# A change to a kernel

A Trainium2 kernel in raw Bass. Each change is traced through the code before it is run; then its result is given, and at the end why.

## The inputs

From the reference program:

~~~python
kernel_name = 'mk_macaron_d1_jaxref_r8_ae3534'
_drawn_inputs = setup_inputs
def setup_inputs(seed: int=0):
    np.random.seed(seed)
    _w = jnp.asarray
    def _L0_attn_setup():
        import jax, jax.numpy as jnp
        import numpy as np
        import math
        DIM = 128
        NUM_HEADS = 16
        HEAD_DIM = DIM // NUM_HEADS
        BATCH = 4
        SEQ = 512
        def _feature_map(x, R):
            x = x / math.sqrt(HEAD_DIM)
            proj = jnp.einsum('bhnd,dm->bhnm', x, R)
            sq_norm = jnp.sum(x * x, axis=-1, keepdims=True)
            return jnp.exp(proj - 0.5 * sq_norm)
        key = jax.random.key(seed)
        ks = jax.random.split(key, 10)
        s = 1.0 / math.sqrt(DIM)
        return {'x': jax.random.normal(ks[0], (BATCH, SEQ, DIM), dtype=jnp.float32), 'Wq': jax.random.normal(ks[1], (DIM, DIM), dtype=jnp.float32) * s, 'bq': jax.random.normal(ks[2], (DIM,), dtype=jnp.float32) * 0.01, 'Wk': jax.random.normal(ks[3], (DIM, DIM), dtype=jnp.float32) * s, 'bk': jax.random.normal(ks[4], (DIM,), dtype=jnp.float32) * 0.01, 'Wv': jax.random.normal(ks[5], (DIM, DIM), dtype=jnp.float32) * s, 'bv': jax.random.normal(ks[6], (DIM,), dtype=jnp.float32) * 0.01, 'Wo': jax.random.normal(ks[7], (DIM, DIM), dtype=jnp.float32) * s, 'bo': jax.random.normal(ks[8], (DIM,), dtype=jnp.float32) * 0.01, 'R': jax.random.normal(ks[9], (HEAD_DIM, HEAD_DIM), dtype=jnp.float32) * 0.4}
    _L0_attn_in = _L0_attn_setup()
    def _L0_ffn_setup():
        import jax, jax.numpy as jnp
        import numpy as np
        LORA_DIM = 16
        LORA_TOKEN_INDEX = 1
        B, S, D, H = (4, 256, 128, 512)
        key = jax.random.key(seed)
        ks = jax.random.split(key, 6)
        x = jax.random.normal(ks[0], (B, S, D), dtype=jnp.float32)
        W1 = jax.random.normal(ks[1], (H, D), dtype=jnp.float32) * 0.02
        b1 = jnp.zeros((H,), dtype=jnp.float32)
        W2 = jax.random.normal(ks[2], (D, H), dtype=jnp.float32) * 0.02
        b2 = jnp.zeros((D,), dtype=jnp.float32)
        scale = jnp.asarray(0.001, dtype=jnp.float32)
        return {'x': x, 'W1': W1, 'b1': b1, 'W2': W2, 'b2': b2, 'scale': scale}
    _L0_ffn_in = _L0_ffn_setup()
    _d = {'L0_attn_x': _L0_attn_in['x'], 'L0_attn_Wq': _L0_attn_in['Wq'], 'L0_attn_bq': _L0_attn_in['bq'], 'L0_attn_Wk': _L0_attn_in['Wk'], 'L0_attn_bk': _L0_attn_in['bk'], 'L0_attn_Wv': _L0_attn_in['Wv'], 'L0_attn_bv': _L0_attn_in['bv'], 'L0_attn_Wo': _L0_attn_in['Wo'], 'L0_attn_bo': _L0_attn_in['bo'], 'L0_attn_R': _L0_attn_in['R'], 'L0_ffn_W1': _L0_ffn_in['W1'], 'L0_ffn_b1': _L0_ffn_in['b1'], 'L0_ffn_W2': _L0_ffn_in['W2'], 'L0_ffn_b2': _L0_ffn_in['b2'], 'L0_ffn_scale': _L0_ffn_in['scale']}
    _x0 = _d['L0_attn_x']
    _d['L0_attn_x'] = jax.random.normal(jax.random.fold_in(jax.random.key(seed), 1), (4, 1024, 128), dtype=_x0.dtype)
    del _x0
    return _d
def setup_inputs(seed=0):
    import zlib
    import numpy as np
    out = dict(_drawn_inputs(seed))
    spreads = {'L0_ffn_b1': (0.0, 0.1), 'L0_ffn_b2': (0.0, 0.1)}
    factors = {'L0_attn_bq': 37.169, 'L0_attn_bk': 8.0, 'L0_attn_bo': 200.0, 'L0_ffn_W1': 2.736}
    for name, (base, spread) in spreads.items():
        noise = np.random.default_rng([zlib.crc32(name.encode()), seed]).standard_normal(out[name].shape)
        drawn = base * np.exp(spread * noise) if base else spread * noise
        out[name] = jnp.asarray(drawn.astype(out[name].dtype))
    for name, factor in factors.items():
        out[name] = (out[name] * factor).astype(out[name].dtype)
    return out
~~~

## The kernel

This version passes the check below. Parts that the changes do not touch are left out, as marked.

~~~python
import numpy as np
from contextlib import ExitStack
import concourse.bass as bass
from concourse import mybir
ALU = mybir.AluOpType
ACT = mybir.ActivationFunctionType
AX = mybir.AxisListType
F32 = mybir.dt.float32
F32R = mybir.dt.float32r
P = 128
D = 128
H = 512
NB, SEQ = 4, 1024
HEADS, HD = 16, 8
TOK = 512
NT = TOK // P
CHUNKS = NB * SEQ // TOK
PER_B = SEQ // TOK
HB = H // P
LORA = 4
LN_EPS, Z_EPS = 1e-5, 1e-8
FC = 2 * CHUNKS
def plan(engine):
    yield "load", 0
    yield "stats", 0
    yield "norm", 0
    yield "rows", 0
    yield "stats", 1
    yield "turn", 0
    yield "norm", 1
# ... lines 31 to 36 stand in the diff
            if f == CHUNKS + 1:
                yield "mix", (NB - 1, 0)
            if k < CHUNKS - 1:
                yield "turn", f + 1
            if k < CHUNKS - 2:
                yield "stats", f + 2
            yield "up", (f, 0)
            if f == CHUNKS + 1:
                yield "mix", (NB - 1, 1)
            if f < CHUNKS and f >= 2:
                yield "astats", f - 2
            yield "up", (f, 1)
            if f == CHUNKS + 1:
                yield "mix", (NB - 1, 2)
            if f < CHUNKS and f >= 3:
                yield "aturn", f - 3
            if k < CHUNKS - 2:
                yield "norm", f + 2
                if k % PER_B == 0:
# ... lines 56 to 61 stand in the diff
                yield "down", (f - 1, 0)
            if f == CHUNKS:
                yield "qturn", CHUNKS - 1
            if f == CHUNKS + 1:
                yield "mix", (NB - 1, 3)
            yield "up", (f, 2)
            if k % PER_B == 1 and k < CHUNKS - 1:
                yield "w1", (f + 1) // PER_B
                yield "w2", (f + 1) // PER_B
            yield "up", (f, 3)
            if f < CHUNKS and f >= 2:
                yield "anorm", f - 2
            if k > 0:
                yield "down", (f - 1, 1)
                yield "down", (f - 1, 2)
                yield "down", (f - 1, 3)
            if f == CHUNKS + 1:
                yield "o", CHUNKS - 2
                yield "o", CHUNKS - 1
            if f == FC - 1:
                for n in range(NT):
                    yield "down", (f, n)
        else:
            a = s - CHUNKS
            b = a // PER_B - 1
            mixing = a % PER_B == 1 and a >= 3
            if a in (CHUNKS - 3, CHUNKS - 2):
                yield "stats", a + 3
            if a < 2:
                yield "astats", a + CHUNKS - 2
            yield "qk", (a, 0)
            yield "qk", (a, 1)
# ... lines 94 to 98 left out
            if a > 0:
                yield "exp", (a - 1, 1)
                yield "z", a - 1
            if a in (CHUNKS - 3, CHUNKS - 2):
                yield "norm", a + 3
                if a == CHUNKS - 3:
                    yield "rows", NB
            if a == 0:
                for m in range(NT):
                    yield "down", (CHUNKS - 1, m)
            yield "qk", (a, 2)
# ... lines 110 to 113 left out
            yield "qk", (a, 3)
# ... lines 115 to 117 left out
            yield "exp", (a, 0)
# ... lines 119 to 128 left out
                yield "turn", CHUNKS
            if a == CHUNKS - 1:
                yield "w1", NB
                yield "w2", NB
                yield "exp", (a, 1)
                yield "z", a
def stats(dve, i, x, bst, mv, veps, s_bst, s_mv, s_veps, s_rstd, s_xn):
    if i >= 2:
        dve.wait_ge(s_rstd, i - 1)
        dve.wait_ge(s_xn, i - 1)
    for n in range(NT):
        ins = dve.bn_stats(bst[:, i % 2, n], x[:, n])
    ins.then_inc(s_bst, 1)
    dve.wait_ge(s_bst, i + 1)
    for n in range(NT):
        ins = dve.bn_aggr(mv[:, i % 2, n], bst[:, i % 2, n])
    ins.then_inc(s_mv, 1)
    dve.wait_ge(s_mv, i + 1)
    dve.tensor_scalar(veps[:, i % 2], mv[:, i % 2, :, 1], LN_EPS, None, ALU.add).then_inc(s_veps, 1)
def build(nc, x, w1t_in, w2t_in, wa_in, cols_in, rows_in, r_in, out, token_rows):
    ctx = ExitStack()
    with ctx:
        def sb(name, shape, dt=F32):
            return ctx.enter_context(nc.sbuf_tensor(name, shape, dt))
        def sem(name):
            return ctx.enter_context(nc.semaphore(name))
        X = sb("X", [P, 3 * CHUNKS, NT, D])
        bst = sb("bst", [P, 2, NT, 6])
        mv = sb("mv", [P, 2, NT, 2])
# ... lines 158 to 163 stand in the diff
        abst = sb("abst", [P, 2, NT, 6])
# ... lines 165 to 172 stand in the diff
        w1t = sb("w1t", [P, H])
        w2n = sb("w2n", [P, HB, D])
        w2t = sb("w2t", [P, HB, D])
        ev = sb("ev", [P, 2 * LORA, D])
        od = sb("od", [P, 2 * LORA])
        scl = sb("scl", [P, 2 * LORA])
        w1r = sb("w1r", [P, LORA, D])
        w1h = sb("w1h", [P, 2, H], F32R)
# ... lines 181 to 201 stand in the diff
        qk = sb("qk", [P, 2, NT, 2, P])
        zs = sb("zs", [P, 2, NT * HEADS])
# ... lines 204 to 212 stand in the diff
        def bank(name):
            return ctx.enter_context(nc.psum_tensor(name, [P, TOK], F32))
        ps_t = bank("ps_t")
        quad = ctx.enter_context(nc.psum_tensor("quad", [P, NT, TOK], F32))
        ps_h = [quad[:, 0], quad[:, 1]]
        ps_y = [quad[:, 2], quad[:, 3]]
        ps_g, ps_r, ps_m = bank("ps_g"), bank("ps_r"), bank("ps_m")
# ... lines 220 to 243 stand in the diff
            return flat[c * TOK:(c + 1) * TOK, :].rearrange("(n p) d -> p n d", p=P)
        def wait(eng, s, n):
            if n > 0:
                eng.wait_ge(s, n)
        def xslot(f):
            return f if f < CHUNKS else f + CHUNKS
        def halves(p, which):
            return quad[:, 2 * p:2 * p + 2, :].rearrange("p n (k w d) -> p w (n k) d", k=2, w=2)[:, which]
        def flat(t):
            return t.rearrange("p n d -> p (n d)")
        def heads(t):
            return t.rearrange("p n (h d) -> p n h d", h=HEADS)
        block = ctx.enter_context(nc.Block())
        @block.sync
        def _(sp):
            sp.dma_start(X[:, 0], chunk_of(x, 0)).then_inc(ld_x[0], 16)
            sp.dma_start(rows[:], rows_in.partition_broadcast(P)).then_inc(ld_rows, 16)
            sp.dma_start(X[:, 1], chunk_of(x, 1)).then_inc(ld_x[1], 16)
            sp.dma_start(wa[:], wa_in).then_inc(ld_wa, 16)
            sp.dma_start(X[:, 2], chunk_of(x, 2)).then_inc(ld_x[2], 16)
            for stage, i in plan("sp"):
                if stage == "rows":
# ... lines 266 to 272 stand in the diff
                    if i == 0:
                        for c in range(3, CHUNKS):
# ... lines 275 to 283 stand in the diff
            pool.memset(ident[:], 0.0).then_inc(k_zero, 1)
# ... lines 285 to 296 stand in the diff
                               pattern=[[-HD, HEADS], [0, HD]], channel_multiplier=1).then_inc(k_bd1, 1)
# ... lines 298 to 304 stand in the diff
                    if i == 0:
                        pool.wait_ge(k_exp, 1)
                    wait(pool, s_xn, i - 1)
                    pool.tensor_tensor(rstd[:, i % 2], veps[:, i % 2], mhalf[:], ALU.pow).then_inc(s_rstd, 1)
                if stage == "astats":
                    pool.wait_ge(a_veps, i + 1)
                    wait(pool, a_xn, i - 1)
                    pool.tensor_tensor(arstd[:, i % 2], aveps[:, i % 2], mhalf[:], ALU.pow).then_inc(a_rstd, 1)
                if stage == "norm":
                    pool.wait_ge(s_xn, i + 1)
                    if i == 0:
                        pool.wait_ge(k_b2h, 1)
                    pool.tensor_tensor(X[:, xslot(i)], X[:, xslot(i)], b2h[:].unsqueeze(1).to_broadcast([P, NT, D]),
                                       ALU.add).then_inc(s_xb, 1)
                if stage == "anorm":
                    pool.wait_ge(a_xn, i + 1)
                    pool.tensor_tensor(X[:, CHUNKS + i], X[:, CHUNKS + i],
                                       rows[:, D:2 * D].unsqueeze(1).to_broadcast([P, NT, D]), ALU.add).then_inc(a_xb, 1)
                if stage == "w2":
                    pool.wait_ge(s_ev, 16 * (i + 1))
                    pool.wait_ge(s_od, i + 1)
                    wait(pool, s_w2, i)
                    pool.tensor_tensor(w2m[:], ev[:, LORA:2 * LORA],
                                       od[:, LORA:2 * LORA].unsqueeze(2).to_broadcast([P, LORA, D]),
                                       ALU.mult).then_inc(s_w2m, 1)
                    pool.wait_ge(s_w2m, i + 1)
                    if i == 0:
                        pool.wait_ge(k_w2t, 1)
                    wait(pool, s_d, NT * PER_B * (i - 1))
                    pool.tensor_tensor(w2e[:, i % 2], flat(w2m[:]).rearrange("p (o k) -> p k o", k=HB),
                                       w2t[:], ALU.add).then_inc(s_w2, 1)
                if stage == "z":
                    pool.wait_ge(s_zr, i + 1)
                    wait(pool, s_qt, i - 1)
                    pool.tensor_tensor(heads(qn[:, i % 2]), heads(qk[:, i % 2, :, 0, :]),
                                       zr[:].unsqueeze(3).to_broadcast([P, NT, HEADS, HD]),
                                       ALU.mult).then_inc(s_qn, 1)
        @block.scalar
        def _(act):
            act.dma_start(w1t[:], w1t_in).then_inc(ld_w1, 16)
# ... lines 345 to 357 stand in the diff
                    act.activation(xh[:, i % 2], ps_t[:], ACT.Copy).then_inc(s_hi, 1)
                if stage == "aturn":
                    act.wait_ge(a_xt, i + 1)
                    act.activation(xah[:, i], ps_m[:], ACT.Copy).then_inc(a_hi, 1)
# ... lines 362 to 368 stand in the diff
                    f, j = i
                    act.wait_ge(s_u, HB * f + j + 1)
                    if j == 0:
                        wait(act, s_d, NT * (f - 1))
                        if f == 0:
                            act.wait_ge(ld_cols, 16)
                    act.activation(gl[:, f % 2, j], ps_h[j % 2], ACT.Gelu, bias=cols[:, j:j + 1]).then_inc(s_gelu, 1)
                if stage == "feat":
                    a, p = i
                    act.wait_ge(s_qk, NT * a + 2 * p + 2)
                    wait(act, s_red, 2 * a + p - 1)
                    act.activation(sq[:, p], halves(p, 0), ACT.Square, scale=0.25).then_inc(s_sq, 1)
                if stage == "exp":
                    a, p = i
                    act.wait_ge(s_sub, 2 * a + p + 1)
                    if p == 0:
                        wait(act, s_g, a - 1)
                        wait(act, s_qn, a - 1)
                    act.activation(qk[:, a % 2, 2 * p:2 * p + 2].rearrange("p n k d -> p (n k) d"), ex[:, p],
                                   ACT.Exp).then_inc(s_exp, 1)
                if stage == "qturn":
                    act.wait_ge(s_qt, i + 1)
                    wait(act, s_o, i - 3)
                    act.activation(qt[:, i % 4], ps_r[:], ACT.Copy).then_inc(s_qte, 1)
# ... lines 393 to 426 stand in the diff
                    else:
                        dve.wait_ge(s_x2, i - CHUNKS + 1)
                    stats(dve, i, X[:, xslot(i)], bst, mv, veps, s_bst, s_mv, s_veps, s_rstd, s_xn)
                if stage == "norm":
                    dve.wait_ge(s_rstd, i + 1)
                    wait(dve, s_xt, i - 1)
                    wait(dve, s_rows, 16 * (i // PER_B))
                    for n in range(NT):
                        ins = dve.tensor_scalar(xn[:, i % 2, n], X[:, xslot(i), n], mv[:, i % 2, n, 0:1],
                                                rstd[:, i % 2, n:n + 1], ALU.subtract, ALU.mult)
                    ins.then_inc(s_xn, 1)
# ... lines 438 to 444 stand in the diff
                    dve.wait_ge(s_x1, i + 1)
                    stats(dve, i, X[:, CHUNKS + i], abst, amv, aveps, a_bst, a_mv, a_veps, a_rstd, a_xn)
# ... lines 447 to 454 stand in the diff
                    dve.tensor_tensor(xl[:, i % 2], ps_t[:], xh[:, i % 2].bitcast(F32), ALU.subtract).then_inc(s_lo, 1)
                    if i % PER_B == 0:
                        w = i // PER_B
# ... lines 458 to 490 stand in the diff
                    dve.tensor_reduce(s8[:, p], sq[:, p].rearrange("p u (h d) -> p (u h) d", h=HEADS),
                                      AX.X, ALU.add).then_inc(s_red, 1)
                    dve.wait_ge(s_red, 2 * a + p + 1)
                    wait(dve, s_exp, 2 * a + p - 1)
                    dve.tensor_tensor(heads(ex[:, p]), heads(halves(p, 1)),
                                      s8[:, p].rearrange("p (u h) -> p u h", u=4).unsqueeze(3).to_broadcast([P, 4, HEADS, HD]),
                                      ALU.subtract).then_inc(s_sub, 1)
                if stage == "z":
                    dve.wait_ge(s_exp, 2 * i + 2)
                    dve.tensor_reduce(zs[:, 0], heads(qk[:, i % 2, :, 0, :]), AX.X, ALU.add).then_inc(s_zs, 1)
                    dve.wait_ge(s_zs, i + 1)
                    dve.tensor_scalar(zs[:, 1], zs[:, 0], Z_EPS, None, ALU.add).then_inc(s_ze, 1)
                    dve.wait_ge(s_ze, i + 1)
                    wait(dve, s_qn, i)
                    dve.reciprocal(flat(zr[:]), zs[:, 1]).then_inc(s_zr, 1)
                if stage == "mix":
                    b, k = i
                    if k == 0:
                        dve.wait_ge(m_gtp, b + 1)
# ... lines 510 to 519 stand in the diff
                    if k == 3:
                        dve.wait_ge(m_mp, b + 1)
                        wait(dve, s_o, PER_B * b)
                        dve.tensor_copy(mo[:], ps_m[:, 3 * D:4 * D]).then_inc(m_mo, 1)
                if stage == "o":
                    dve.wait_ge(s_o, i + 1)
                    dve.wait_ge(a_xb, i + 1)
                    dve.tensor_tensor(flat(X[:, 2 * CHUNKS + i]), ps_o[i][:], flat(X[:, CHUNKS + i]),
                                      ALU.add).then_inc(s_x2, 1)
# ... lines 529 to 547 stand in the diff
                        pe.wait_ge(k_id, 1)
                    wait(pe, s_lo, i)
                    wait(pe, s_od, (i + 1) // PER_B)
                    if i == CHUNKS:
                        pe.wait_ge(s_x2, CHUNKS - 4)
# ... lines 553 to 571 stand in the diff
                    pe.matmul(ps_h[j % 2], w1h[:, w, blk], xl[:, f % 2], start=False, stop=False)
                    pe.matmul(ps_h[j % 2], w1l[:, w, blk], xh[:, f % 2], start=False, stop=True).then_inc(s_u, 1)
                if stage == "down":
                    f, n = i
                    if n == 0:
                        pe.wait_ge(s_gelu, HB * (f + 1))
# ... lines 578 to 585 stand in the diff
                    a, n = i
                    if n == 0:
                        pe.wait_ge(a_lo, a + 1)
# ... lines 589 to 596 stand in the diff
                        wait(pe, s_sub, 2 * a + n // 2 - 1)
                    to = quad[:, n]
# ... lines 599 to 606 stand in the diff
                    for n in range(NT):
                        ins = pe.transpose(ps_r[:, n * P:(n + 1) * P], qn[:, i % 2, n], ident[:])
                    ins.then_inc(s_qt, 1)
                if stage == "gram":
# ... lines 611 to 621 stand in the diff
                    b, k = i
                    if k == 0:
                        pe.wait_ge(m_gs, b + 1)
# ... lines 625 to 634 stand in the diff
                    if k == 3:
                        pe.wait_ge(m_kt, b + 1)
                        pe.matmul(ps_m[:, 3 * D:4 * D], kvt[:], wa[:, 3], start=True, stop=True).then_inc(m_mp, 1)
                if stage == "o":
                    pe.wait_ge(m_mo, i // PER_B + 1)
                    pe.wait_ge(s_qte, i + 1)
                    wait(pe, s_x2, i)
                    for n in range(NT):
                        ins = pe.matmul(ps_o[i][:, n * P:(n + 1) * P], qt[:, i % 4, n * P:(n + 1) * P], mo[:],
                                        start=True, stop=True)
                    ins.then_inc(s_o, 1)
def kernel(**inputs):
    import numpy as _np
    import concourse.bacc as _bacc
    from concourse import mybir as _mybir
    from concourse.bass_utils import run_bass_kernel_spmd as _run
    x, wq, bq, wk, bk, wv, bv, wo, bo, r = [_np.asarray(inputs["L0_attn_" + n]) for n in (
        "x", "Wq", "bq", "Wk", "bk", "Wv", "bv", "Wo", "bo", "R")]
    w1, b1, w2, b2, scale = [_np.asarray(inputs["L0_ffn_" + n]) for n in ("W1", "b1", "W2", "b2", "scale")]
    laid_out = {
# ... lines 655 to 663 stand in the diff
    arrays, args = {}, []
    for name, a in laid_out.items():
        a = _np.ascontiguousarray(a)
        arrays[f"in_{name}_dram"] = a
        args.append(nc.dram_tensor(f"in_{name}_dram", a.shape, _mybir.dt.from_np(a.dtype), kind="ExternalInput").ap())
    args.append(nc.dram_tensor("out_0_dram", (NB, SEQ, D), _mybir.dt.float32, kind="ExternalOutput").ap())
    args.append(nc.dram_tensor("token_rows", (2 * NB, 4 * LORA, D), _mybir.dt.float32, kind="Internal").ap())
    build(nc, *args)
    result = _run(nc, [arrays], core_ids=[0])
    return result.results[0]["out_0_dram"]
~~~

## The check

Each version is built for the chip and then run in the instruction-level simulator with its race detector on. The run must end, and the outputs must be finite and agree with the reference within bounds. A version can fail by a data race, a semaphore race, a deadlock, NaN or inf, wrong values, a read of memory that it has not written, or a refusal by the build. The simulator fills memory that was never written with NaN and refuses most reads of bytes that still belong to an earlier tile.

## Change 1, to the kernel above

~~~diff
--- before.py
+++ after.py
@@ -31,6 +31,7 @@
     yield "w1", 0
     yield "w2", 0
     for s in range(3 * CHUNKS):
+        yield "step", s
         if s < CHUNKS or s >= 2 * CHUNKS:
             f = s if s < CHUNKS else s - CHUNKS
             k = f % CHUNKS
@@ -56,6 +57,7 @@
                     yield "rows", (f + 2) // PER_B
             if f == 0:
                 yield "constants", 0
+                yield "split weights", 0
             if f == CHUNKS:
                 yield "gram", CHUNKS - 1
             if k > 0:
@@ -158,6 +160,7 @@
         veps = sb("veps", [P, 2, NT])
         rstd = sb("rstd", [P, 2, NT])
         mhalf = sb("mhalf", [P, NT])
+        table = sb("table", [P, 1])
         xn = sb("xn", [P, 2, NT, D])
         xh = sb("xh", [P, 2, TOK], F32R)
         xl = sb("xl", [P, 2, TOK], F32R)
@@ -165,8 +168,9 @@
         amv = sb("amv", [P, 2, NT, 2])
         aveps = sb("aveps", [P, 2, NT])
         arstd = sb("arstd", [P, 2, NT])
+        amr = sb("amr", [P, 2, NT])
         anmr = sb("anmr", [P, 2, NT])
-        xa = sb("xa", [P, CHUNKS, NT, D + 2])
+        xa = sb("xa", [P, CHUNKS, NT, D])
         xah = sb("xah", [P, CHUNKS, TOK], F32R)
         xal = sb("xal", [P, CHUNKS, TOK], F32R)
         gl = sb("gl", [P, 2, HB, TOK])
@@ -181,21 +185,21 @@
         w1l = sb("w1l", [P, 2, H], F32R)
         w2m = sb("w2m", [P, LORA, D])
         w2e = sb("w2e", [P, 2, HB, D])
-        cols = sb("cols", [P, HB + 4])
-        rows = sb("rows", [P, 3 * D + 1])
+        cols = sb("cols", [P, HB + 3])
+        rows = sb("rows", [P, 2 * D + 1])
         b2h = sb("b2h", [P, D])
         ident = sb("ident", [P, P])
         bd = sb("bd", [P, HEADS, HD])
         rrep = sb("rrep", [P, HD])
-        rbd = sb("rbd", [P, P])
-        wa = sb("wa", [P, 6, D])
-        war = sb("war", [P, 2, 2, D])
+        irbd = sb("irbd", [P, 2, P])
+        wa = sb("wa", [P, 4, D])
+        wsum = sb("wsum", [P, 3])
+        vd = sb("vd", [P, 3])
+        vs = sb("vs", [P, 3])
+        wb = sb("wb", [P, 3, D])
+        wv2 = sb("wv2", [P, D])
         wah = sb("wah", [P, TOK], F32R)
         wal = sb("wal", [P, TOK], F32R)
-        bhi = sb("bhi", [2, TOK], F32R)
-        brow = sb("brow", [P, TOK], F32R)
-        ones = sb("ones", [P, P], F32R)
-        negm = sb("negm", [2, 1])
         sq = sb("sq", [P, 2, 4, P])
         s8 = sb("s8", [P, 2, 4 * HEADS])
         ex = sb("ex", [P, 2, 4, P])
@@ -204,9 +208,8 @@
         zr = sb("zr", [P, NT, HEADS])
         qn = sb("qn", [P, 2, NT, P])
         qt = sb("qt", [P, 4, TOK])
-        gs = sb("gs", [P, D + 2])
+        gs = sb("gs", [P, D])
         gt = sb("gt", [P, D])
-        kvb = sb("kvb", [P, D])
         kvm = sb("kvm", [P, D])
         kvt = sb("kvt", [P, D])
         mo = sb("mo", [P, D])
@@ -220,24 +223,23 @@
         ps_o = [ps_t] * (CHUNKS - 4) + [ps_m] * 3 + [ps_r]
         ld_x = [sem(f"ld_x{c}") for c in range(CHUNKS)]
         ld_w1, ld_w2, ld_cols, ld_rows, ld_wa, ld_r = [sem(f"ld_{n}") for n in ("w1", "w2", "cols", "rows", "wa", "r")]
-        k_exp, k_zero, k_id, k_bd0, k_bd1, k_bd = [sem(f"k_{n}") for n in ("exp", "zero", "id", "bd0", "bd1", "bd")]
-        k_neg0, k_neg, k_brow, k_ones, k_col = [sem(f"k_{n}") for n in ("neg0", "neg", "brow", "ones", "col")]
-        k_scl, k_b2h, k_w2t, k_rbd, k_wps, k_bps = [sem(f"k_{n}") for n in ("scl", "b2h", "w2t", "rbd", "wps", "bps")]
-        k_war, k_wah, k_wal, k_bhi, k_bias = [sem(f"k_{n}") for n in ("war", "wah", "wal", "bhi", "bias")]
+        k_exp, k_sel, k_zero, k_id, k_bd0, k_bd1, k_bd = [sem(f"k_{n}") for n in ("exp", "sel", "zero", "id", "bd0", "bd1", "bd")]
+        k_scl, k_b2h, k_w2t, k_rbd, k_wsum, k_vd = [sem(f"k_{n}") for n in ("scl", "b2h", "w2t", "rbd", "wsum", "vd")]
+        k_vs, k_wb, k_war, k_wv, k_wah, k_wal, k_wv2 = [sem(f"k_{n}") for n in ("vs", "wb", "war", "wv", "wah", "wal", "wv2")]
         s_bst, s_mv, s_veps, s_rstd, s_xn, s_xt, s_hi, s_lo, s_xb = [
             sem(f"s_{n}") for n in ("bst", "mv", "veps", "rstd", "xn", "xt", "hi", "lo", "xb")]
         s_u, s_gelu, s_d = sem("s_u"), sem("s_gelu"), sem("s_d")
         s_x1, s_x3 = sem("s_x1"), sem("s_x3")
         s_rows, s_ev = sem("s_rows"), sem("s_ev")
         s_od, s_w1r, s_w1h, s_w1, s_w2m, s_w2 = [sem(f"s_{n}") for n in ("od", "w1r", "w1h", "w1", "w2m", "w2")]
-        a_bst, a_mv, a_veps, a_rstd, a_nmr, a_xn, a_xt, a_hi, a_lo, a_xb = [
-            sem(f"a_{n}") for n in ("bst", "mv", "veps", "rstd", "nmr", "xn", "xt", "hi", "lo", "xb")]
+        a_bst, a_mv, a_veps, a_rstd, a_mr, a_nmr, a_xn, a_xt, a_hi, a_lo, a_xb = [
+            sem(f"a_{n}") for n in ("bst", "mv", "veps", "rstd", "mr", "nmr", "xn", "xt", "hi", "lo", "xb")]
         s_qk = sem("s_qk")
         s_sq, s_red, s_sub, s_exp = [sem(f"s_{n}") for n in ("sq", "red", "sub", "exp")]
         s_zs, s_ze, s_zr, s_qn, s_qt, s_qte, s_g, s_o, s_x2 = [
             sem(f"s_{n}") for n in ("zs", "ze", "zr", "qn", "qt", "qte", "g", "o", "x2")]
-        m_gs, m_gtp, m_gt, m_kv, m_kvb, m_kvm, m_ktp, m_kt, m_mp, m_mo = [
-            sem(f"m_{n}") for n in ("gs", "gtp", "gt", "kv", "kvb", "kvm", "ktp", "kt", "mp", "mo")]
+        m_gs, m_gtp, m_gt, m_kv, m_kvm, m_ktp, m_kt, m_mp, m_mo = [
+            sem(f"m_{n}") for n in ("gs", "gtp", "gt", "kv", "kvm", "ktp", "kt", "mp", "mo")]
         s_out = sem("s_out")
         def chunk_of(t, c):
             flat = t.rearrange("b s d -> (b s) d")
@@ -266,7 +268,7 @@
                     sp.wait_ge(s_xn, PER_B * i + 1)
                     sp.dma_start(token_rows[i], xn[1:1 + 4 * LORA, 0, 0, :]).then_inc(s_rows, 16)
                     sp.wait_ge(s_rows, 16 * (i + 1))
-                    wait(sp, s_w1r, i)
+                    wait(sp, s_w1r, LORA * i)
                     wait(sp, s_w2m, i)
                     even = token_rows[i].rearrange("(n two) d -> two n d", two=2)[0]
                     sp.dma_start(ev[:], even.partition_broadcast(P)).then_inc(s_ev, 16)
@@ -275,9 +277,12 @@
                             sp.dma_start(X[:, c], chunk_of(x, c)).then_inc(ld_x[c], 16)
                 if stage == "down" and i[0] >= CHUNKS and i[1] == NT - 1:
                     c = i[0] - CHUNKS
-                    sp.wait_ge(s_x3, c + 1)
-                    sp.dma_start(chunk_of(out, c), X[:, xslot(i[0])]).then_inc(s_out, 16)
-            sp.wait_ge(s_out, 16 * CHUNKS)
+                    parts = 2 if c == CHUNKS - 1 else 1
+                    for h in range(parts):
+                        tiles = slice(NT // parts * h, NT // parts * (h + 1))
+                        sp.wait_ge(s_x3, c + h + 1)
+                        sp.dma_start(chunk_of(out, c)[:, tiles], X[:, xslot(i[0]), tiles]).then_inc(s_out, 16)
+            sp.wait_ge(s_out, 16 * (CHUNKS + 1))
         @block.gpsimd
         def _(pool):
             pool.memset(mhalf[:], -0.5).then_inc(k_exp, 1)
@@ -285,12 +290,10 @@
             pool.wait_ge(k_zero, 1)
             pool.affine_select(out=ident[:], in_=ident[:], compare_op=ALU.not_equal, fill=1.0, base=0,
                                pattern=[[-1, P]], channel_multiplier=1).then_inc(k_id, 1)
-            pool.memset(ones[:].bitcast(F32), 1.0).then_inc(k_ones, 1)
-            pool.memset(negm[:], -1.0).then_inc(k_neg0, 1)
-            pool.wait_ge(k_neg0, 1)
-            pool.affine_select(out=negm[:], in_=negm[:], compare_op=ALU.is_gt, fill=0.0, base=0,
-                               pattern=[[0, 1]], channel_multiplier=1).then_inc(k_neg, 1)
-            pool.memset(brow[:].bitcast(F32), 0.0).then_inc(k_brow, 1)
+            pool.memset(irbd[:, 0], 0.0).then_inc(k_zero, 1)
+            pool.wait_ge(k_zero, 2)
+            pool.affine_select(out=irbd[:, 0], in_=irbd[:, 0], compare_op=ALU.not_equal, fill=1.0, base=0,
+                               pattern=[[-1, P]], channel_multiplier=1).then_inc(k_id, 1)
             pool.memset(bd[:], 1.0).then_inc(k_bd0, 1)
             pool.wait_ge(k_bd0, 1)
             pool.affine_select(out=bd[:], in_=bd[:], compare_op=ALU.is_ge, fill=0.0, base=0,
@@ -298,7 +301,6 @@
             pool.wait_ge(k_bd1, 1)
             pool.affine_select(out=bd[:], in_=bd[:], compare_op=ALU.is_ge, fill=0.0, base=HD - 1,
                                pattern=[[HD, HEADS], [0, HD]], channel_multiplier=-1).then_inc(k_bd, 1)
-            pool.memset(xa[:, :, :, D:D + 2], 1.0).then_inc(k_col, 1)
             for stage, i in plan("pool"):
                 if stage == "stats":
                     pool.wait_ge(s_veps, i + 1)
@@ -345,13 +347,15 @@
             act.dma_start(w2n[:], w2t_in).then_inc(ld_w2, 16)
             act.dma_start(cols[:], cols_in).then_inc(ld_cols, 16)
             act.dma_start(rrep[:], r_in.partition_broadcast(HEADS)).then_inc(ld_r, 16)
+            act.wait_ge(k_exp, 1)
+            act.activation(table[:], mhalf[:, 0:1], ACT.Gelu)
             for stage, i in plan("act"):
                 if stage == "load":
                     act.wait_ge(ld_w2, 16)
                     act.activation(flat(w2t[:]), flat(w2n[:]), ACT.Copy, scale=0.5).then_inc(k_w2t, 1)
-                if stage == "constants":
-                    act.wait_ge(k_war, 4)
-                    act.activation(wah[:], war[:].rearrange("p k w d -> p (k w d)"), ACT.Copy).then_inc(k_wah, 1)
+                if stage == "split weights":
+                    act.wait_ge(k_war, 1)
+                    act.activation(wah[:], ps_r[:], ACT.Copy).then_inc(k_wah, 1)
                 if stage == "turn":
                     act.wait_ge(s_xt, i + 1)
                     wait(act, s_u, HB * (i - 1))
@@ -362,7 +366,7 @@
                 if stage == "anorm":
                     act.wait_ge(a_nmr, i + 1)
                     for n in range(NT):
-                        ins = act.activation(xa[:, i, n, 0:D], X[:, CHUNKS + i, n], ACT.Identity,
+                        ins = act.activation(xa[:, i, n], X[:, CHUNKS + i, n], ACT.Identity,
                                              bias=anmr[:, i % 2, n:n + 1], scale=arstd[:, i % 2, n:n + 1])
                     ins.then_inc(a_xn, 1)
                 if stage == "up":
@@ -393,34 +397,34 @@
                 if stage == "gram" and i % PER_B == PER_B - 1:
                     b = i // PER_B
                     act.wait_ge(s_g, i + 1)
-                    wait(act, m_kvb, b)
-                    act.activation(gs[:, 0:D + 1], ps_g[:, 0:D + 1], ACT.Copy).then_inc(m_gs, 1)
+                    wait(act, m_gtp, b)
+                    act.activation(gs[:], ps_g[:, 0:D], ACT.Copy).then_inc(m_gs, 1)
         @block.vector
         def _(dve):
             for stage, i in plan("dve"):
                 if stage == "constants":
                     dve.wait_ge(k_bd, 1)
                     dve.wait_ge(ld_r, 16)
-                    dve.scalar_tensor_tensor(out=rbd[:].rearrange("p (h d) -> p h d", h=HEADS),
+                    dve.scalar_tensor_tensor(out=irbd[:, 1].rearrange("p (h d) -> p h d", h=HEADS),
                                              in0=rrep[:].unsqueeze(1).to_broadcast([P, HEADS, HD]),
                                              scalar=float(HD) ** -0.5, in1=bd[:], op0=ALU.mult,
                                              op1=ALU.mult).then_inc(k_rbd, 1)
                     dve.wait_ge(ld_wa, 16)
-                    for k in range(2):
-                        dve.tensor_copy(war[:, k, 0], wa[:, k]).then_inc(k_war, 1)
-                    dve.wait_ge(k_wps, 1)
-                    for k in range(2):
-                        dve.tensor_copy(war[:, k, 1], ps_r[:, k * D:(k + 1) * D]).then_inc(k_war, 1)
-                    dve.wait_ge(k_bps, 1)
-                    dve.tensor_copy(bhi[:], ps_g[0:2, :]).then_inc(k_bhi, 1)
-                    dve.wait_ge(k_bhi, 1)
-                    dve.wait_ge(k_neg, 1)
-                    dve.wait_ge(k_brow, 1)
-                    dve.scalar_tensor_tensor(out=brow[0:2, :], in0=bhi[:].bitcast(F32), scalar=negm[:, 0:1],
-                                             in1=ps_g[0:2, :], op0=ALU.mult, op1=ALU.add).then_inc(k_bias, 1)
+                    dve.tensor_reduce(wsum[:], wa[:, 0:3], AX.X, ALU.add).then_inc(k_wsum, 1)
+                    dve.wait_ge(k_wsum, 1)
+                    dve.wait_ge(ld_cols, 16)
+                    dve.tensor_tensor(vd[:], cols[:, HB:HB + 3], wsum[:], ALU.subtract).then_inc(k_vd, 1)
+                    dve.wait_ge(k_vd, 1)
+                    dve.tensor_scalar(vs[:], vd[:], 1.0 / D, None, ALU.mult).then_inc(k_vs, 1)
+                    dve.wait_ge(k_vs, 1)
+                    for k in range(3):
+                        ins = dve.tensor_scalar(wb[:, k], wa[:, k], vs[:, k:k + 1], None, ALU.add)
+                    ins.then_inc(k_wb, 1)
+                if stage == "split weights":
                     dve.wait_ge(k_wah, 1)
-                    dve.tensor_tensor(wal[:], war[:].rearrange("p k w d -> p (k w d)"), wah[:].bitcast(F32),
-                                      ALU.subtract).then_inc(k_wal, 1)
+                    dve.tensor_tensor(wal[:], ps_r[:], wah[:].bitcast(F32), ALU.subtract).then_inc(k_wal, 1)
+                    dve.wait_ge(k_wv, 1)
+                    dve.tensor_copy(wv2[:], ps_g[:, 0:D]).then_inc(k_wv2, 1)
                 if stage == "stats":
                     if i < CHUNKS:
                         dve.wait_ge(ld_x[i], 16)
@@ -438,7 +442,7 @@
                     if i == 0:
                         dve.wait_ge(ld_rows, 16)
                         dve.tensor_scalar(b2h[:], rows[:, 0:D], 0.5, None, ALU.mult).then_inc(k_b2h, 1)
-                        s = rows[:, 3 * D:3 * D + 1].to_broadcast([P, LORA])
+                        s = rows[:, 2 * D:2 * D + 1].to_broadcast([P, LORA])
                         dve.tensor_copy(scl[:, 0:LORA], s).then_inc(k_scl, 1)
                         dve.tensor_scalar(scl[:, LORA:], s, 0.5, None, ALU.mult).then_inc(k_scl, 1)
                 if stage == "astats":
@@ -447,8 +451,9 @@
                 if stage == "anorm":
                     dve.wait_ge(a_rstd, i + 1)
                     wait(dve, a_xn, i - 1)
-                    dve.scalar_tensor_tensor(out=anmr[:, i % 2], in0=amv[:, i % 2, :, 0], scalar=-1.0,
-                                             in1=arstd[:, i % 2], op0=ALU.mult, op1=ALU.mult).then_inc(a_nmr, 1)
+                    dve.tensor_tensor(amr[:, i % 2], amv[:, i % 2, :, 0], arstd[:, i % 2], ALU.mult).then_inc(a_mr, 1)
+                    dve.wait_ge(a_mr, i + 1)
+                    dve.tensor_scalar(anmr[:, i % 2], amr[:, i % 2], -1.0, 1.0, ALU.mult, ALU.add).then_inc(a_nmr, 1)
                 if stage == "turn":
                     dve.wait_ge(s_hi, i + 1)
                     wait(dve, s_u, HB * (i - 1))
@@ -458,33 +463,47 @@
                         if w == 0:
                             dve.wait_ge(k_scl, 2)
                         wait(dve, s_w2m, w)
-                        wait(dve, s_w1r, w)
+                        wait(dve, s_w1r, LORA * w)
                         dve.tensor_tensor(od[:], ps_t[:, 2:2 + 4 * LORA:2], scl[:], ALU.mult).then_inc(s_od, 1)
                 if stage == "aturn":
                     dve.wait_ge(a_hi, i + 1)
                     dve.tensor_tensor(xal[:, i], ps_m[:], xah[:, i].bitcast(F32), ALU.subtract).then_inc(a_lo, 1)
                 if stage == "w1":
-                    dve.wait_ge(s_ev, 16 * (i + 1))
                     dve.wait_ge(s_od, i + 1)
                     if i == 0:
                         dve.wait_ge(ld_w1, 16)
-                    wait(dve, s_w1, i)
-                    for j in range(LORA):
-                        ins = dve.scalar_tensor_tensor(out=w1r[:, j], in0=ev[:, j], scalar=od[:, j:j + 1],
-                                                       in1=w1t[:, j * D:(j + 1) * D], op0=ALU.mult, op1=ALU.add)
-                    ins.then_inc(s_w1r, 1)
-                    dve.wait_ge(s_w1r, i + 1)
-                    wait(dve, s_u, HB * PER_B * (i - 1))
-                    dve.tensor_copy(w1h[:, i % 2], flat(w1r[:])).then_inc(s_w1h, 1)
-                    dve.wait_ge(s_w1h, i + 1)
-                    dve.tensor_tensor(w1l[:, i % 2], flat(w1r[:]), w1h[:, i % 2].bitcast(F32), ALU.subtract).then_inc(s_w1, 1)
+                        dve.wait_ge(k_sel, 1)
+                    else:
+                        dve.wait_ge(s_ev, 16 * (i + 1))
+                        dve.wait_ge(s_w1, LORA * i)
+                    even = ps_m[:].rearrange("p (j d) -> p j d", j=LORA) if i == 0 else ev
+                    for j in range(LORA + 2):
+                        if j < LORA:
+                            dve.scalar_tensor_tensor(out=w1r[:, j], in0=even[:, j], scalar=od[:, j:j + 1],
+                                                     in1=w1t[:, j * D:(j + 1) * D], op0=ALU.mult,
+                                                     op1=ALU.add).then_inc(s_w1r, 1)
+                        if 1 <= j <= LORA:
+                            dve.wait_ge(s_w1r, LORA * i + j)
+                            if j == 1:
+                                wait(dve, s_u, HB * PER_B * (i - 1))
+                            dve.tensor_copy(w1h[:, i % 2, (j - 1) * D:j * D], w1r[:, j - 1]).then_inc(s_w1h, 1)
+                        if j >= 2:
+                            blk = slice((j - 2) * D, (j - 1) * D)
+                            dve.wait_ge(s_w1h, LORA * i + j - 1)
+                            dve.tensor_tensor(w1l[:, i % 2, blk], w1r[:, j - 2], w1h[:, i % 2, blk].bitcast(F32),
+                                              ALU.subtract).then_inc(s_w1, 1)
                 if stage == "down" and i[1] == NT - 1:
                     f = i[0]
-                    dve.wait_ge(s_d, NT * (f + 1))
+                    to = CHUNKS + f if f < CHUNKS else xslot(f)
                     dve.wait_ge(s_xb, f + 1)
-                    to = CHUNKS + f if f < CHUNKS else xslot(f)
-                    dve.tensor_tensor(flat(X[:, to]), ps_y[f % 2], flat(X[:, xslot(f)]), ALU.add).then_inc(
-                        s_x1 if f < CHUNKS else s_x3, 1)
+                    parts = 2 if f == FC - 1 else 1
+                    for h in range(parts):
+                        tiles, part = NT // parts, TOK // parts
+                        dve.wait_ge(s_d, NT * f + tiles * (h + 1))
+                        dve.tensor_tensor(flat(X[:, to, tiles * h:tiles * (h + 1)]),
+                                          (ps_g if h == 1 else ps_y[f % 2])[:, part * h:part * (h + 1)],
+                                          flat(X[:, xslot(f), tiles * h:tiles * (h + 1)]), ALU.add).then_inc(
+                            s_x1 if f < CHUNKS else s_x3, 1)
                 if stage == "feat":
                     a, p = i
                     dve.wait_ge(s_sq, 2 * a + p + 1)
@@ -510,10 +529,7 @@
                         dve.tensor_copy(gt[:], ps_m[:, 0:D]).then_inc(m_gt, 1)
                     if k == 1:
                         dve.wait_ge(m_kv, b + 1)
-                        dve.scalar_tensor_tensor(out=kvb[:], in0=rows[:, 2 * D:3 * D], scalar=gs[:, D:D + 1],
-                                                 in1=ps_m[:, D:2 * D], op0=ALU.mult, op1=ALU.add).then_inc(m_kvb, 1)
-                        dve.wait_ge(m_kvb, b + 1)
-                        dve.tensor_tensor(kvm[:], kvb[:], flat(bd[:]), ALU.mult).then_inc(m_kvm, 1)
+                        dve.tensor_tensor(kvm[:], ps_m[:, D:2 * D], flat(bd[:]), ALU.mult).then_inc(m_kvm, 1)
                     if k == 2:
                         dve.wait_ge(m_ktp, b + 1)
                         dve.tensor_copy(kvt[:], ps_m[:, 2 * D:3 * D]).then_inc(m_kt, 1)
@@ -529,19 +545,14 @@
         @block.tensor
         def _(pe):
             for stage, i in plan("pe"):
-                if stage == "constants":
-                    pe.wait_ge(ld_wa, 16)
-                    pe.wait_ge(ld_cols, 16)
-                    pe.wait_ge(k_id, 1)
+                if stage == "split weights":
+                    pe.wait_ge(k_wb, 1)
+                    pe.wait_ge(k_id, 2)
                     pe.wait_ge(k_rbd, 1)
                     for k in range(2):
-                        ins = pe.matmul(ps_r[:, k * D:(k + 1) * D], wa[:, 4 + k], rbd[:], start=True, stop=True)
-                    ins.then_inc(k_wps, 1)
-                    for k in range(2):
-                        b = cols[:, HB + 2 * k:HB + 2 * k + 2]
-                        pe.matmul(ps_g[0:2, 2 * k * D:(2 * k + 1) * D], b, ident[:], start=True, stop=True)
-                        ins = pe.matmul(ps_g[0:2, (2 * k + 1) * D:(2 * k + 2) * D], b, rbd[:], start=True, stop=True)
-                    ins.then_inc(k_bps, 1)
+                        ins = pe.matmul(ps_r[:, 2 * k * D:2 * (k + 1) * D], wb[:, k], flat(irbd[:]), start=True, stop=True)
+                    ins.then_inc(k_war, 1)
+                    pe.transpose(ps_g[:, 0:D], wb[:, 2], ident[:]).then_inc(k_wv, 1)
                 if stage == "turn":
                     pe.wait_ge(s_xn, i + 1)
                     if i == 0:
@@ -553,19 +564,26 @@
                     for n in range(NT):
                         ins = pe.transpose(ps_t[:, n * P:(n + 1) * P], xn[:, i % 2, n], ident[:])
                     ins.then_inc(s_xt, 1)
+                    if i == 0:
+                        for j in range(LORA):
+                            ins = pe.matmul(ps_m[:, j * D:(j + 1) * D], ident[:, 2 * j + 1:2 * j + 2].to_broadcast([P, P]),
+                                            xn[:, 0, 0], start=True, stop=True)
+                        ins.then_inc(k_sel, 1)
                 if stage == "aturn":
                     pe.wait_ge(a_xn, i + 1)
                     wait(pe, a_lo, i)
+                    if i == 0:
+                        pe.wait_ge(s_w1r, LORA)
                     for n in range(NT):
-                        ins = pe.transpose(ps_m[:, n * P:(n + 1) * P], xa[:, i, n, 0:D], ident[:])
+                        ins = pe.transpose(ps_m[:, n * P:(n + 1) * P], xa[:, i, n], ident[:])
                     ins.then_inc(a_xt, 1)
                 if stage == "up":
                     f, j = i
                     if j == 0:
                         pe.wait_ge(s_lo, f + 1)
-                        pe.wait_ge(s_w1, f // PER_B + 1)
                         if f == CHUNKS:
                             pe.wait_ge(s_sub, 2 * CHUNKS)
+                    pe.wait_ge(s_w1, LORA * (f // PER_B) + j + 1)
                     wait(pe, s_gelu, HB * f + j - 1)
                     blk, w = slice(j * P, (j + 1) * P), f // PER_B % 2
                     pe.matmul(ps_h[j % 2], w1h[:, w, blk], xh[:, f % 2], start=True, stop=False)
@@ -578,8 +596,9 @@
                         pe.wait_ge(s_w2, f // PER_B + 1)
                         wait(pe, s_x1, min(f - 1, CHUNKS))
                         wait(pe, s_x3, f - 1 - CHUNKS)
+                    y = ps_g if f == FC - 1 and n >= NT // 2 else ps_y[f % 2]
                     for j in range(HB):
-                        ins = pe.matmul(ps_y[f % 2][:, n * P:(n + 1) * P], gl[:, f % 2, j, n * P:(n + 1) * P], w2e[:, f // PER_B % 2, j],
+                        ins = pe.matmul(y[:, n * P:(n + 1) * P], gl[:, f % 2, j, n * P:(n + 1) * P], w2e[:, f // PER_B % 2, j],
                                         start=(j == 0), stop=(j == HB - 1))
                     ins.then_inc(s_d, 1)
                 if stage == "qk":
@@ -589,8 +608,6 @@
                         if a == 0:
                             pe.wait_ge(s_gelu, HB * CHUNKS)
                             pe.wait_ge(k_wal, 1)
-                            pe.wait_ge(k_bias, 1)
-                            pe.wait_ge(k_ones, 1)
                     if a == 0 and n >= 2:
                         pe.wait_ge(s_x1, CHUNKS - 1 + n - 2)
                     if n % 2 == 0:
@@ -599,8 +616,7 @@
                     tile = slice(n * P, (n + 1) * P)
                     pe.matmul(to, xah[:, a, tile], wah[:], start=True, stop=False)
                     pe.matmul(to, xah[:, a, tile], wal[:], start=False, stop=False)
-                    pe.matmul(to, xal[:, a, tile], wah[:], start=False, stop=False)
-                    pe.matmul(to, ones[:], brow[:], start=False, stop=True).then_inc(s_qk, 1)
+                    pe.matmul(to, xal[:, a, tile], wah[:], start=False, stop=True).then_inc(s_qk, 1)
                 if stage == "qturn":
                     pe.wait_ge(s_qn, i + 1)
                     wait(pe, s_qte, i)
@@ -611,11 +627,11 @@
                     k = i % PER_B
                     pe.wait_ge(s_exp, 2 * i + 2)
                     if i == 0:
-                        pe.wait_ge(k_col, 1)
+                        pe.wait_ge(k_wv2, 1)
                     if k == 0:
                         wait(pe, m_gs, i // PER_B)
                     for n in range(NT):
-                        ins = pe.matmul(ps_g[:, 0:D + 1], qk[:, i % 2, n, 1, :], xa[:, i, n, 0:D + 1],
+                        ins = pe.matmul(ps_g[:, 0:D], qk[:, i % 2, n, 1, :], xa[:, i, n],
                                         start=(k == 0 and n == 0), stop=(k == PER_B - 1 and n == NT - 1))
                     ins.then_inc(s_g, 1)
                 if stage == "mix":
@@ -625,10 +641,10 @@
                         pe.wait_ge(a_lo, CHUNKS)
                         if b == NB - 1:
                             pe.wait_ge(s_x2, PER_B * b)
-                        pe.transpose(ps_m[:, 0:D], gs[:, 0:D], ident[:]).then_inc(m_gtp, 1)
+                        pe.transpose(ps_m[:, 0:D], gs[:], ident[:]).then_inc(m_gtp, 1)
                     if k == 1:
                         pe.wait_ge(m_gt, b + 1)
-                        pe.matmul(ps_m[:, D:2 * D], gt[:], wa[:, 2], start=True, stop=True).then_inc(m_kv, 1)
+                        pe.matmul(ps_m[:, D:2 * D], gt[:], wv2[:], start=True, stop=True).then_inc(m_kv, 1)
                     if k == 2:
                         pe.wait_ge(m_kvm, b + 1)
                         pe.transpose(ps_m[:, 2 * D:3 * D], kvm[:], ident[:]).then_inc(m_ktp, 1)
@@ -655,9 +671,9 @@
         "x": x,
         "w1t": w1.T,
         "w2t": w2.T.reshape(HB, P, D).transpose(1, 0, 2),
-        "wa": _np.stack([wq.T, wk.T, wv.T, wo.T, wq, wk], axis=1),
-        "cols": _np.concatenate([b1.reshape(HB, P), _np.stack([bq, bq, bk, bk])]).T,
-        "rows": _np.concatenate([b2, bo, bv, scale.reshape(1)]),
+        "wa": _np.stack([wq, wk, wv, wo.T], axis=1),
+        "cols": _np.concatenate([b1.reshape(HB, P), _np.stack([bq, bk, bv])]).T,
+        "rows": _np.concatenate([b2, bo, scale.reshape(1)]),
         "r": r,
     }
     nc = _bacc.Bacc("TRN2", target_bir_lowering=False, num_devices=1)
~~~

### Trace

1. Hunks in order.
 - `plan` gains `"step"` and `"split weights"`.
 - Buffers: new `table`, `amr`, `irbd`, `wsum`, `vd`, `vs`, `wb`, `wv2`. `xa` loses 2 columns, `cols` is HB+3, `rows` is 2D+1, `gs` is D. `brow`, `ones`, `war`, `kvb` and others go.
 - Semaphores: `k_sel`, `a_mr`, `k_wb`, `k_wv2` and others arrive; `m_kvb`, `k_bias` and others leave.
 - SP: `LORA * i` on `s_w1r`, and the last store in two parts.
 - Pool: `irbd[:, 0]` identity, with second increments of `k_zero` and `k_id`.
 - ACT: Gelu warm-up, `wah` from `ps_r`, `gs` waits on `m_gtp`.
 - DVE: weight folding, `anmr` with +1, `w1` per block, last `down` in halves, `kvm` direct.
 - PE: folded weights in `ps_r`/`ps_g`, row selection in `ps_m`, half of the last `down` in `ps_g`, bias matmul removed.
 - Host: `wa`, `cols`, `rows` repacked.

2. Do the new stages disturb an engine? `"step"` matches no printed handler. `"split weights"` follows `"constants"` at f=0. DVE runs constants to `k_wb`; PE waits `k_wb`, `k_id` 2 and `k_rbd`, then raises `k_war`; ACT waits it and raises `k_wah`; DVE subtracts. Pool raises `k_bd` and both `k_id` increments before its loop. The chain is acyclic.

3. Can `k_id` >= 1 be met by the wrong increment? The ident select comes first, then the memset of `irbd[:, 0]`, `pool.wait_ge(k_zero, 2)`, then the second select. Both increments come from Pool, and the GPSIMD queue is FIFO; each core takes the selects in order and an instruction completes only when all cores have. The first value therefore means ident. `k_zero` is built likewise, with a wait on 1 between its increments.

4. Is the folded bias algebra right? `wb[o,k,d] = w[o,d] + vs[o]`, with `vs = (b - sum_d w)/128`. Activations become xn+1, from `anmr = -mean*rstd + 1`. The product is w·xn + vs·sum(xn) + sum w + 128·vs. A normalized row sums to about 0, leaving w·xn + b. Host `wa` now holds wq, wk, wv with the output feature on partitions, so `tensor_reduce` over X gives one sum per output, matching `cols[:, 4:7]`. `cols` has 4+3 rows and `rows` 128+128+1.

5. Layout of `ps_r`: for k=0, columns 0:256 take `wb[:,0].T @ [I | rbd]`; k=1 takes 256:512. That is k, w, d, the order `halves` expects, 2 KiB in one bank. The second `start=True` clears bits, not data, as the Trainium skill's PSUM page says, and neither product accumulates later. `ps_r` is next written by `qturn`, behind `qk`, which waits `k_wal`.

6. Value path: `ps_g[:, 0:D]` receives `wb[:,2]` transposed, [d, o]. DVE copies it to `wv2` and raises `k_wv2`. Gram i=0 waits for that before overwriting `ps_g`. Mix computes `gt.T @ wv2`, which carries bv times the sum of key features, the term `kvb` used to add. `wa[:, 3]` is still wo.T; PE lost its `ld_wa` wait, but `k_wb` comes from DVE after DVE's own `ld_wa` wait.

7. Is the selected row correct? SP sends rows 1..16, and `even` is rows 1,3,5,...,15. The new matmul has stationary `ident[:, 2j+1]` broadcast over 128 columns: each output row is xn row 2j+1, for j=0..3 rows 1,3,5,7. These equal `ev[:, 0:4]`. The stationary is a dim-0-partition pattern with step 0, both operands fp32 in SBUF. `w1` takes one PSUM tensor, one SBUF tensor and an SBUF scalar, within the one-PSUM-tensor limit.

8. Does `norm` 2 overwrite `xn` slot 0 while the selection still reads it? For PE's reads DVE waits only `s_xt` >= 1 there, and `s_xt` rises before the selection matmuls. The plan, however, places `"w1", 0` before the loop that yields norm 2, and DVE's `w1` 0 has `dve.wait_ge(k_sel, 1)`, raised by the last selection. That wait closes the write-after-read.

9. Is `ps_m` overwritten before `w1` 0 reads it? The next writer is aturn 0: `if i == 0: pe.wait_ge(s_w1r, LORA)`. All four DVE reads raise `s_w1r` by one, so 4 means all done.

10. `w1` by block. For i=0: j=0 writes w1r0; j=1 writes w1r1, waits `s_w1r` 1, copies block 0; j=2 waits 2, copies block 1, waits `s_w1h` 1, writes w1l0; j=5 waits `s_w1h` 4, writes w1l3. For i=2, `s_w1` 8 frees `w1r`, and `s_u` 8 means ups of f=0,1 are done with slot 0. PE up (f,j) waits `LORA*(f//2)+j+1`: (0,0) 1, (4,2) 11, (15,3) 32, the final total. Last group i=7 waits `s_u` 48, f up to 11, so slot 1's users f=10,11 are complete.

11. Other `s_w1r` users: SP rows i waits 4i before replacing `ev`; DVE turn w waits 4w before replacing `od`. Turn 2 waits 4, delivered by `w1` 0. SP also keeps `s_w2m` for Pool's half.

12. `amr` reuse: anorm i waits `a_xn` i-1, so ACT finished i-2, itself behind `a_nmr` i-1; slot i%2's reader is done. The read after write has `a_mr` i+1.

13. `gs` reuse: ACT waits `m_gtp` b. The transpose is now the only reader, since the `gs[:, D:D+1]` scalar is gone. `kvm` is rewritten after DVE's earlier `m_ktp` wait.

14. Final down, f=15: n=0,1 go to `ps_y[1]`, n=2,3 to `ps_g` columns 256:512. DVE waits `s_d` 62 then 64: the first half reads one bank while PE writes another. Is `ps_g` free? Mix (3,0) at f=9 had PE wait `m_gs` 4, after ACT's last read. `s_x3` runs 1..9; SP waits 8 and 9 for c=7, issues 9 stores, and waits 144. For f<15, parts=1 gives `s_d` 4f+4 and width 512.

15. Warm-up: ACT reads `mhalf` after `k_exp` 1, writes `table`, which nothing reads. `qk` now stops on the third matmul; the accumulation still starts with `start=True` and `xa` is fully written by ACT, 128 columns.

16. Weighing: no fault was found. The riskiest new access is the selection's read of `xn[:, 0, 0]` after `s_xt`, closed by `dve.wait_ge(k_sel, 1)`. Remaining doubt lies in the step-0 stationary operand, for which the Trainium skill does not say more, and in small rounding from the +1 shift. The forecast is a pass.

Verdict before the run: it passes the check (chance of passing: 88 in 100).

### Result

The version passed the check.

## Why change 1 passed

A near version failed with a data race:

~~~text
PsumBankConflict: PSUM bank conflict (core 0): DVE READ(quad) and the earlier PE WRITE(quad) both use PSUM bank 4, partitions 0-31, and nothing orders them: the earlier instruction is PE instruction #759 and engine DVE is only synchronized with PE instructions through #751.
Prior Instruction I-2851 :  PE Matmult out=[dt.float32@quad_set+1920:[[2048, 128], [1, 128]]] in=[dt.float32@w2e_set+896:[[1024, 128], [1, 128]], dt.float32@gl_set+3968:[[4096, 128], [1, 128]]] start_tensor_calc=False stop_tensor_calc=True tile_size=(128, 128) tile_position=(0, 0)  update:S[s_d]++1
[cut]
~~~

From that version to this one:

~~~diff
--- before.py
+++ after.py
@@ -501,5 +501,6 @@
                         tiles, part = NT // parts, TOK // parts
                         dve.wait_ge(s_d, NT * f + tiles * (h + 1))
-                        dve.tensor_tensor(flat(X[:, to, tiles * h:tiles * (h + 1)]), ps_y[f % 2][:, part * h:part * (h + 1)],
+                        dve.tensor_tensor(flat(X[:, to, tiles * h:tiles * (h + 1)]),
+                                          (ps_g if h == 1 else ps_y[f % 2])[:, part * h:part * (h + 1)],
                                           flat(X[:, xslot(f), tiles * h:tiles * (h + 1)]), ALU.add).then_inc(
                             s_x1 if f < CHUNKS else s_x3, 1)
@@ -596,6 +597,7 @@
                         wait(pe, s_x1, min(f - 1, CHUNKS))
                         wait(pe, s_x3, f - 1 - CHUNKS)
+                    y = ps_g if f == FC - 1 and n >= NT // 2 else ps_y[f % 2]
                     for j in range(HB):
-                        ins = pe.matmul(ps_y[f % 2][:, n * P:(n + 1) * P], gl[:, f % 2, j, n * P:(n + 1) * P], w2e[:, f // PER_B % 2, j],
+                        ins = pe.matmul(y[:, n * P:(n + 1) * P], gl[:, f % 2, j, n * P:(n + 1) * P], w2e[:, f // PER_B % 2, j],
                                         start=(j == 0), stop=(j == HB - 1))
                     ins.then_inc(s_d, 1)
~~~

The easiest place to break is the last `down`, f = 15, whose result is now added in two halves. DVE starts the first half at `s_d` >= 62, when only tiles n = 0 and 1 are done, while PE goes on to n = 2 and 3.

In the near version all four tiles lie in `ps_y[1]`, which is `quad[:, 3]`. The message's write at `quad_set+1920` is 3*512 + 384, tile n = 3. PE #759 is eight matmuls past #751, and each tile takes `HB` = 4, so DVE was synchronized only through n = 1. It read columns 0:256 of bank 4 while n = 2 and 3 were still unordered writers of that bank.

The rule comes from the message and from the Trainium skill's PSUM page: PSUM must be ordered by bank and 32-partition quadrant, and disjoint columns still collide.

`y = ps_g if f == FC - 1 and n >= NT // 2 else ps_y[f % 2]` sends tiles 2 and 3 to another bank. DVE reads that bank through `(ps_g if h == 1 else ps_y[f % 2])` only after `s_d` 64. `ps_g` is free by then, since PE waited for `m_gs` 4 at mix (3, 0) in f = 9, after its last reader on ACT.

The trace in hindsight. The forecast was right. Step 14 decided it: waits of 62 then 64, first half in `ps_y[1]`, second in `ps_g`, whose last reader is covered by `m_gs` 4. Its counts hold on a recount: nine increments of `s_x3`, nine stores and a final wait of 144. The selection hazards of steps 8 and 9 are closed by `k_sel` and `s_w1r` 4, and the `w1` counts 11, 32 and 48 are right. The pass settles step 16's doubt about the broadcast stationary operand for the build and simulator, and the rounding of the +1 shift for this check's bounds; a chip run of either is not run. Step 16 ranks the selection read as riskiest, while the near version failed at the split that step 14 had tested.

To carry over. When a PSUM result is split so that VectorE starts on the first part while TensorE still writes the rest, check that the two parts lie in different banks, since disjoint columns do not separate them. Then check that the borrowed bank's last reader is ordered before the new writes.
